# A change to a kernel

A Trainium2 kernel in raw Bass. Each change is traced through the code before it is run; then its result is given, and at the end why.

## The inputs

From the reference program:

~~~python
kernel_name = 'mk_gnn_resnorm_d4_gnn_r8_45e1c8'
~~~

The reference program's inputs, by name, type and shape:

~~~text
x: float32 [6250, 128]
src: int32 [106250]
dst: int32 [106250]
L0_gnn_W: float32 [128, 128]
L0_gnn_att_src: float32 [4, 32]
L0_gnn_att_dst: float32 [4, 32]
L0_gnn_bias: float32 [128]
L1_gnn_W1: float32 [128, 128]
L1_gnn_b1: float32 [128]
L1_gnn_W2: float32 [128, 1]
L1_gnn_b2: float32 [1]
L1_gnn_W4: float32 [128, 128]
L1_gnn_b4: float32 [128]
L2_gnn_Wq: float32 [128, 128]
L2_gnn_Wk: float32 [128, 128]
L2_gnn_Wv: float32 [128, 128]
L2_gnn_W_gcn: float32 [128, 128]
L2_gnn_b_gcn: float32 [128]
L2_gnn_W_lin: float32 [128, 128]
L2_gnn_b_lin: float32 [128]
L3_gnn_eps: float32 []
L3_gnn_W1: float32 [128, 128]
L3_gnn_b1: float32 [128]
L3_gnn_g1: float32 [128]
L3_gnn_be1: float32 [128]
L3_gnn_W2: float32 [128, 128]
L3_gnn_b2: float32 [128]
L3_gnn_g2: float32 [128]
L3_gnn_be2: float32 [128]
~~~

## The kernel

This version passes the check below. Parts that the changes do not touch are left out, as marked.

~~~python
import numpy as np
from contextlib import ExitStack
import concourse.bass as bass
from concourse import mybir
P = 128
N = 6250
E = 106250
D = 128
H = 4
HC = D // H
NB = -(-N // P)
LAST = N - (NB - 1) * P
CB = 7
NCH = NB // CB
TILES = -(-E // P)
BT = 4
RB = 4
RT = RB * BT
ITERS = -(-TILES // RT)
IC = -(-(ITERS + 1) * RT // P)
TPAD = IC * P
FULL = E // P
REST = E - FULL * P
SLOPE = 0.2
ALPHA, BETA = 0.6, 0.4
LN_EPS = 1e-5
# ... lines 27 to 38 stand in the diff
AX = mybir.AxisListType
class Chain:
    def __init__(self, eng, sem):
        self.eng, self.sem, self.n, self.i, self.per = eng, sem, 0, None, 0
    def enter(self, i, per):
        self.i, self.per, self.start = i, per, self.n
# ... lines 45 to 47 left out
    def mark(self, ins):
        ins.then_inc(self.sem, 1)
        self.n += 1
    def wait(self):
        self.eng.wait_ge(self.sem, self.n if self.i is None else self.i * self.per + self.n)
# ... lines 53 to 59 stand in the diff
            return ctx.enter_context(nc.sbuf_tensor(name, shape, dt))
        def sem(name):
            return ctx.enter_context(nc.semaphore(name))
        X = sb("X", [P, NB, D])
        AB = sb("AB", [P, NB + 1, WAB])
        sums = sb("sums", [P, NB + 1, WS])
        selfw = sb("selfw", [P, NB, H])
        valid = sb("valid", [P, NB])
        dinv = sb("dinv", [P, NB])
        ABf = AB[:, :, :].rearrange("p b c -> p (b c)")
# ... lines 70 to 88 stand in the diff
        wB = sb("wB", [P, 2 * D])
        wX = sb("wX", [P, 2 * D + 2])
# ... lines 91 to 93 left out
        row = {k: sb(f"row_{k}", [P, D]) for k in ("bias", "b1", "w2", "b4", "blin")}
        col = {k: sb(f"col_{k}", [P, 1]) for k in
# ... lines 96 to 99 left out
        relv = sb("relv", [P, IC, P])
# ... lines 101 to 114 left out
        bank = [ctx.enter_context(nc.psum_tensor(f"bank{i}", [P, 512], F32)) for i in range(8)]
# ... lines 116 to 125 left out
        def chunk(t, c, of=slice(None)):
            return t[:, bass.ds(c * CB, CB), of]
        def table_rows(l, c):
            return table[l].rearrange("(b p) c -> p b c", p=P)[:, bass.ds(c * CB, CB), :]
        def first_blocks(eng, tile, count):
            return nc.values_load_multi_w_load_instructions(
                blk[0:1, bass.ds(tile, count)], engines=[eng.engine], min_val=0, max_val=NB - 1,
                skip_runtime_bounds_check_because="every dst is below N")[1]
# ... lines 134 to 136 left out
            eng.sem_inc(S("gate" + str(eng.engine)[-4:]), 1)
        def normalise(dve, seq, nb, S, k, mask, to=lambda j: res[:, j, :]):
# ... lines 139 to 157 left out
        NORM = 3 * CB + 1
        def prepare():
            def S(name):
                return sem("prep", name)
# ... lines 162 to 180 left out
            with nc.Block() as block:
                @block.sync
                def _(sp):
                    sp.wait_ge(S("filled"), 1)
                    t0 = (IC - 1) * P
                    for v, name in ((dst_t, "dst"), (src_t, "src")):
                        e = a[name]
                        sp.dma_start(v[:, 0:IC - 1, :], e[0:t0 * P].rearrange("(c p e) -> p c e", p=P, e=P)).then_inc(S("idx"), 16)
# ... lines 189 to 201 stand in the diff
                    seq.mark(pool.memset(dst_t[:, IC - 1, :], FAR))
                    seq.mark(pool.memset(src_t[:, IC - 1, :], 0))
                    seq.mark(pool.memset(blk[:, :], 0))
                    seq.link(pool.memset(X[:, NB - 1, :], 0.0))
                    pool.sem_inc(S("filled"), 1)
                    seq.mark(pool.memset(ident[:, :], 0.0))
                    seq.mark(pool.memset(hmask[:, :], 1.0))
# ... lines 209 to 214 stand in the diff
                                                base=0, pattern=[[-1, P]], channel_multiplier=1))
                    seq.mark(pool.affine_select(out=valid[:, NB - 1:NB], in_=valid[:, NB - 1:NB], compare_op=ALU.is_ge,
                                                fill=0.0, base=LAST - 1, pattern=[[0, 1]], channel_multiplier=-1))
                    seq.link(pool.affine_select(out=hmask[:, :], in_=hmask[:, :], compare_op=ALU.is_ge, fill=0.0,
                                                base=0, pattern=[[-HC, H]], channel_multiplier=1))
                    seq.link(pool.affine_select(out=hmask[:, :], in_=hmask[:, :], compare_op=ALU.is_ge, fill=0.0,
                                                base=HC - 1, pattern=[[HC, H]], channel_multiplier=-1))
# ... lines 222 to 228 stand in the diff
                        act.dma_start(to, of).then_inc(S("w"), 16)
                    act.wait_ge(S("w"), 16 * len(loads))
                    act.sem_inc(S("weights"), 1)
                    act.wait_ge(S("wt"), 1)
                    act.activation(W["t"][:, :], bank[4][:, 0:P], ACT.Copy).then_inc(S("wt_sb"), 1)
                    act.activation(W["qT"][:, :], bank[4][:, P:2 * P], ACT.Copy).then_inc(S("wt_sb"), 1)
                    act.activation(W["kT"][:, :], bank[4][:, 2 * P:3 * P], ACT.Copy).then_inc(S("wt_sb"), 1)
# ... lines 236 to 261 left out
                def _(dve):
# ... lines 263 to 267 left out
                    seq.link(dve.tensor_copy(firstf[:, :], firsti[:, :]))
                    seq.mark(dve.tensor_copy(src_f, src_t))
# ... lines 270 to 275 stand in the diff
                    dve.wait_ge(S("weights"), 1)
                    seq.mark(dve.tensor_scalar(att[:, 0:H], hmask[:, :], col["as"][:, :], None, op0=ALU.mult))
                    seq.mark(dve.tensor_scalar(att[:, H:2 * H], hmask[:, :], col["ad"][:, :], None, op0=ALU.mult))
                    seq.link(dve.tensor_scalar(W["gram"][:, :], ones[:, :], col["bg"][:, :], None, op0=ALU.mult))
                    dve.sem_inc(S("att"), 1)
                    for j in range(2 * IC):
                        dve.wait_ge(S("turned"), min(4 * (j // 4) + 4, 2 * IC))
# ... lines 283 to 287 left out
        def project():
            def S(name):
                return sem("proj", name)
            with nc.Block() as block:
                @block.tensor
                def _(pe):
                    pe.sem_inc(S("turned"), 1)
# ... lines 295 to 321 left out
                def _(dve):
# ... lines 323 to 330 left out
                    a_s, a_d = AB[:, 0:NB, D:D + H], AB[:, 0:NB, D + H:D + 2 * H]
# ... lines 332 to 345 left out
                    seq.link(dve.tensor_tensor(own[:, :, :], own[:, :, :], AB[:, 0:NB, D + 2 * H:D + 3 * H], ALU.subtract))
                    dve.sem_inc(S("selfz"), 1)
                @block.sync
# ... lines 349 to 357 stand in the diff
                    in_offset=bass.IndirectOffsetOnAxis(ap=index, axis=0)).then_inc(S(f"landed{q}"), 16)
            for q in range(RB):
                for k in range(BT):
                    gather(q, k, srcI[:, q * BT + k:q * BT + k + 1])
# ... lines 362 to 374 stand in the diff
            act.activation(idx[:, q * BT:(q + 1) * BT], srcI[:, bass.ds(i * RT + (q + RB) * BT, BT)],
                           ACT.Copy).then_inc(S("staged"), 1)
        def mark_nodes(dve, S, tile, k):
            dve.tensor_scalar(onehot[:, k, :], iota[:, :], relF[:, bass.ds(tile, 1)], None,
                              op0=ALU.is_equal).then_inc(S("hot"), 1)
        def add_sums(dve, S, tile, k, block, width):
            dve.wait_ge(S("summed"), tile + 1)
            dve.wait_ge(S("added"), tile + 2)
            to = sums[:, bass.ds(block, 2), 0:width]
            dve.tensor_tensor(to, to, bank[4 + k % 2][:, 0:2 * width].rearrange("p (b c) -> p b c", b=2),
                              ALU.add).then_inc(S("added"), 1)
        def sum_tile(pe, S, tile, k, value, width):
            pe.wait_ge(S("added"), tile + 1)
            for b in range(2):
# ... lines 389 to 486 stand in the diff
            with nc.Block() as block:
                @block.vector
# ... lines 489 to 495 stand in the diff
                        seq.link(dve.tensor_tensor(for_heads, chunk(AB, c, slice(0, D)).rearrange("p b (h c) -> p b h c", h=H),
# ... lines 497 to 502 stand in the diff
                        seq.link(dve.scalar_tensor_tensor(tmp[:, :, :], tmp[:, :, :], 0.0, chunk(X, c), op0=ALU.max, op1=ALU.add))
                        dve.wait_ge(S("turned"), c * CB + 1)
                        dve.wait_ge(S("kept"), c + 1)
                        normalise(dve, seq, CB, S, c + 1, valid[:, bass.ds(c * CB, CB)])
                        dve.sem_inc(S("res"), 1)
                        seq.leave(NCH)
# ... lines 509 to 522 stand in the diff
                    with pe.Fori(0, NCH) as c:
                        pe.wait_ge(S("res"), c + 1)
                        pe.transpose(bank[0][:, 0:P], res[:, 0, :], ident[:, :]).then_inc(S("turned"), 1)
                        for j in range(CB):
                            if j + 1 < CB:
                                t = pe.transpose(bank[(j + 1) % 2][:, 0:P], res[:, j + 1, :], ident[:, :])
                                t.then_inc(S("turned"), 1)
# ... lines 530 to 534 left out
                def _(act):
                    act.sem_inc(S("ab"), 2)
                    with act.Fori(0, NCH) as c:
# ... lines 538 to 542 left out
                        for j in range(CB):
                            act.wait_ge(S("turned"), c * CB + j + 2)
                            act.activation(xT[:, j % 2, :], bank[j % 2][:, 0:P], ACT.Copy).then_inc(S("xT"), 1)
                            if j:
                                to_ab(j - 1)
                        to_ab(CB - 1)
                @block.sync
# ... lines 550 to 558 stand in the diff
                return sem("e1", name)
# ... lines 560 to 651 stand in the diff
            with nc.Block() as block:
# ... lines 653 to 660 stand in the diff
                        seq.enter(c, 5 + NORM + 1)
                        def per_node(t):
                            return t.unsqueeze(2).broadcast_to([P, CB, D]) if len(t.shape) == 2 else t.broadcast_to([P, CB, D])
                        r4 = chunk(AB, c, slice(D, 2 * D))
                        seq.link(dve.scalar_tensor_tensor(tmp[:, :, :], chunk(sums, c, slice(D, D + 1)).broadcast_to([P, CB, D]), 1.0, chunk(X, c),
# ... lines 666 to 672 stand in the diff
                        dve.wait_ge(S("kept"), c + 1)
                        normalise(dve, seq, CB, S, c + 1, valid[:, bass.ds(c * CB, CB)])
                        dve.sem_inc(S("res"), 1)
                        seq.link(dve.tensor_tensor(r4, res[:, :, :], dinv[:, bass.ds(c * CB, CB)].unsqueeze(2).broadcast_to([P, CB, D]), ALU.mult))
                        dve.sem_inc(S("scaled"), 1)
                        seq.leave(NCH)
                @block.gpsimd
                def _(pool):
                    pool.sem_inc(S("kept"), 1)
                    with pool.Fori(0, NCH) as c:
                        pool.wait_ge(S("sums_used"), c + 1)
                        pool.tensor_copy(chunk(sums, c), zeros(CB, WS)).then_inc(S("cleared"), 1)
                        pool.wait_ge(S("res"), c + 1)
                        pool.tensor_copy(chunk(X, c), res[:, :, :]).then_inc(S("kept"), 1)
                    pool.wait_ge(S("kept"), NCH + 1)
                    pool.wait_ge(S("cleared"), NCH)
# ... lines 689 to 704 left out
                def _(act):
                    act.wait_ge(S("deg"), 1)
                    act.activation(dinv[:, :], dinv[:, :], ACT.Sqrt, bias=ones[:, 0:1]).then_inc(S("rootdeg"), 1)
                    with act.Fori(0, NCH) as c:
                        roots(act, CB, S, c + 1)
                @block.sync
                def _(sp):
                    with sp.Fori(0, NCH) as c:
                        sp.wait_ge(S("scaled"), c + 1)
                        sp.dma_start(table_rows(2, c), chunk(AB, c, slice(D, 2 * D))).then_inc(S("stored"), 16)
                    sp.wait_ge(S("stored"), 16 * NCH)
        def plain_edge_loops(S, l, before_pe, before_act, before_dve):
# ... lines 717 to 723 stand in the diff
                    with pe.Fori(0, ITERS) as i:
                        for q in range(RB):
                            t0, m = i * RT + q * BT, (q % 2) * BT
                            pe.wait_ge(S(f"landed{q}"), (i + 1) * 16 * BT)
                            for k in range(BT):
                                pe.wait_ge(S("hot"), t0 + k + 1)
                                sum_tile(pe, S, t0 + k, m + k, rows[:, q * BT + k, 0:D], D)
                @block.scalar
                def _(act):
                    before_act(act)
                    with act.Fori(0, ITERS) as i:
                        for q in range(RB):
                            act.wait_ge(S(f"landed{q}"), (i + 1) * 16 * BT)
                            stage_indices(act, S, i, q)
                @block.vector
                def _(dve):
                    before_dve(dve)
                    dve.sem_inc(S("added"), 2)
# ... lines 742 to 750 stand in the diff
        def edges2():
            def S(name):
                return sem("e2", name)
# ... lines 754 to 768 left out
                pe.sem_inc(S("turned"), 1)
# ... lines 770 to 833 left out
            def S(name):
                return sem("n2", name)
# ... lines 836 to 864 left out
                        pool.tensor_copy(chunk(sums, c), zeros(CB, WS)).then_inc(S("cleared"), 1)
# ... lines 866 to 871 left out
                    pe.sem_inc(S("turned"), 1)
# ... lines 873 to 882 left out
                def _(act):
                    with act.Fori(0, NCH) as c:
                        for j in range(CB):
                            act.wait_ge(S("turned"), c * CB + j + 2)
                            act.activation(xT[:, j % 2, :], bank[j % 2][:, 0:P], ACT.Copy).then_inc(S("xT"), 1)
                        roots(act, CB, S, c + 1)
                @block.sync
                def _(sp):
                    with sp.Fori(0, NCH) as c:
                        sp.wait_ge(S("kept"), c + 2)
                        sp.dma_start(table_rows(3, c), chunk(X, c)).then_inc(S("stored"), 16)
                    sp.wait_ge(S("stored"), 16 * NCH)
# ... lines 895 to 898 left out
        def nodes3():
            def S(name):
                return sem("n3", name)
# ... lines 902 to 907 left out
            with nc.Block() as block:
# ... lines 909 to 946 left out
                    pe.sem_inc(S("turned"), 1)
# ... lines 948 to 974 left out
                def _(pool):
                    pool.sem_inc(S("done"), 2)
                @block.scalar
                def _(act):
# ... lines 979 to 985 left out
                    def product(layer):
                        def step(m, width, b):
                            act.wait_ge(S("p" + layer), m + 1)
                            act.activation(HT[1][:, bass.ds(m * FM, width)], bank[2 + b][:, 0:width], ACT.Identity,
                                           bias=col["lb" + layer][:, :]).then_inc(S("y" + layer), 1)
# ... lines 991 to 995 left out
                    def relu1(m, width, b):
                        act.activation(HT[0][:, bass.ds(m * FM, width)], HT[1][:, bass.ds(m * FM, width)], ACT.Relu,
                                       bias=bnmv[:, 5:6], scale=bnmv[:, 4:5]).then_inc(S("relu1"), 1)
# ... lines 999 to 1001 left out
                    def relu2(m, width, b):
                        act.wait_ge(S("back"), m + 1)
                        act.activation(relu[b].rearrange("p k f -> p (k f)")[:, 0:width], HT[1][:, bass.ds(m * FM, width)], ACT.Relu,
                                       bias=bnmv[:, 5:6], scale=bnmv[:, 4:5]).then_inc(S("relu2"), 1)
# ... lines 1006 to 1008 left out
                def _(sp):
                    with sp.Fori(0, NFM) as m:
                        sp.wait_ge(S("done"), m + 3)
                        sp.dma_start(out[0:NFM * FM].rearrange("(b p) c -> p b c", p=P)[:, bass.ds(m * 4, 4), :],
                                     X[:, bass.ds(m * 4, 4), :]).then_inc(S("wrote"), 16)
                    sp.wait_ge(S("done"), NFM + 3)
                    sp.dma_start(out[NFM * FM:N], X[0:FREST, NB - 1, :]).then_inc(S("wrote"), 16)
                    sp.wait_ge(S("wrote"), 16 * (NFM + 1))
# ... lines 1017 to 1031 left out
def kernel(**inputs):
# ... lines 1033 to 1035 left out
    arrays, args = {}, {}
    for name in INPUTS:
        v = np.ascontiguousarray(inputs[name])
        v = v.reshape(v.shape or (1,))
# ... lines 1040 to 1045 stand in the diff
~~~

## The check

Each version is built for the chip and then run in the instruction-level simulator with its race detector on. The run must end, and the outputs must be finite and agree with the reference within bounds. A version can fail by a data race, a semaphore race, a deadlock, NaN or inf, wrong values, a read of memory that it has not written, or a refusal by the build. The simulator fills memory that was never written with NaN and refuses most reads of bytes that still belong to an earlier tile.

## Change 1, to the kernel above

~~~diff
--- before.py
+++ after.py
@@ -27,12 +27,13 @@
 BN_EPS = 1e-5
 RANGE = 60.0
 FAR = 30000
-WS = D + H
+WS = D + H + 1
 WAB = 2 * D
 FM = 512
 NFM = N // FM
 FREST = N - NFM * FM
 F32 = mybir.dt.float32
+BF16 = mybir.dt.bfloat16
 I32 = mybir.dt.int32
 ALU = mybir.AluOpType
 ACT = mybir.ActivationFunctionType
@@ -53,7 +54,7 @@
     def link(self, ins):
         self.mark(ins)
         self.wait()
-def gnn(nc, a, out, table):
+def gnn(nc, a, out, table, rel):
     ctx = ExitStack()
     with ctx:
         def sb(name, shape, dt=F32):
@@ -70,19 +71,24 @@
         HT = [ABf[:, 0:NB * P], ABf[:, NB * P:2 * NB * P]]
         srcI = sb("srcI", [P, TPAD], I32)
         relF = sb("relF", [P, TPAD])
-        blk = sb("blk", [1, TPAD], I32)
+        blk = sb("blk", [1, BT + TPAD], I32)
+        relB = sb("relB", [P, RB, BT * P], BF16)
         idx = sb("idx", [P, RT], I32)
         onehot = sb("onehot", [P, 2 * BT, 2 * P])
-        onehotT = sb("onehotT", [P, BT, 2, P])
-        rows = sb("rows", [P, RT, 2 * D])
+        onehotT = sb("onehotT", [P, 2, 2, BT * P])
+        dist = sb("dist", [P, 2, 2 * P])
+        rows = sb("rows", [P, RT, 2 * D + 1])
         msg = sb("msg", [P, 2 * BT, WS])
         diff = sb("diff", [P, 2, BT, D])
-        prod = sb("prod", [P, D])
+        minus = sb("minus", [P, BT])
         score = sb("score", [P, 2, BT, H])
         logit = sb("logit", [P, 2, BT])
         ident = sb("ident", [P, P])
         ones = sb("ones", [P, P])
         iota = sb("iota", [P, 2 * P])
+        node = sb("node", [P, 2])
+        degree = sb("degree", [P, NB])
+        relb = sb("relb", [P, IC, P], BF16)
         hmask = sb("hmask", [P, H])
         eps_ln = sb("eps_ln", [P, 1])
         wA = sb("wA", [P, D + 2 * H])
@@ -189,13 +195,15 @@
                         sp.dma_start(v[0:FULL - t0, IC - 1, :], e[t0 * P:FULL * P].rearrange("(p e) -> p e", e=P)).then_inc(S("idx"), 16)
                         sp.dma_start(v[FULL - t0:FULL - t0 + 1, IC - 1, 0:REST],
                                      e[FULL * P:E].rearrange("(p e) -> p e", p=1)).then_inc(S("idx"), 16)
-                    sp.dma_start(blk[0:1, 0:FULL], a["dst"][0:FULL * P].rearrange("(t e) -> e t", e=P)[0:1, :],
+                    sp.dma_start(blk[0:1, BT:BT + FULL], a["dst"][0:FULL * P].rearrange("(t e) -> e t", e=P)[0:1, :],
                                  allow_slow_non_contiguous=True).then_inc(S("first"), 16)
-                    sp.dma_start(blk[0:1, FULL:FULL + 1],
+                    sp.dma_start(blk[0:1, BT + FULL:BT + FULL + 1],
                                  a["dst"][FULL * P:FULL * P + 1].rearrange("(p e) -> p e", p=1)).then_inc(S("first"), 16)
                     sp.dma_start(X[:, 0:NB - 1, :], a["x"][0:(NB - 1) * P].rearrange("(b p) c -> p b c", p=P)).then_inc(S("x"), 16)
                     sp.dma_start(X[0:LAST, NB - 1, :], a["x"][(NB - 1) * P:N]).then_inc(S("x"), 16)
-                    sp.wait_ge(S("x"), 32)
+                    sp.wait_ge(S("relb"), 1)
+                    sp.dma_start(rel.rearrange("(c p e) -> p c e", p=P, e=P), relb[:, :, :]).then_inc(S("x"), 16)
+                    sp.wait_ge(S("x"), 48)
                 @block.gpsimd
                 def _(pool):
                     seq = Chain(pool, S("pool"))
@@ -209,6 +217,8 @@
                     seq.mark(pool.memset(valid[:, :], 1.0))
                     seq.mark(pool.memset(ones[:, :], 1.0))
                     seq.mark(pool.memset(eps_ln[:, :], LN_EPS))
+                    seq.mark(pool.iota(node[:, :], pattern=[[P, 2]], base=0, channel_multiplier=1,
+                                       allow_small_or_imprecise_dtypes=True))
                     seq.link(pool.iota(iota[:, :], pattern=[[1, 2 * P]], base=0, channel_multiplier=0,
                                        allow_small_or_imprecise_dtypes=True))
                     seq.mark(pool.affine_select(out=ident[:, :], in_=ident[:, :], compare_op=ALU.not_equal, fill=1.0,
@@ -222,7 +232,8 @@
                     pool.sem_inc(S("consts"), 1)
                     seq.mark(pool.memset(sums[:, :, :], 0.0))
                     seq.mark(pool.memset(AB[:, NB, :], 0.0))
-                    seq.link(pool.memset(msg[:, :, D:D + H], 1.0))
+                    seq.mark(pool.memset(rows[:, :, 2 * D:2 * D + 1], 1.0))
+                    seq.link(pool.memset(msg[:, :, WS - 1:WS], 1.0))
                 @block.scalar
                 def _(act):
                     for to, of in loads:
@@ -270,6 +281,7 @@
                     seq.link(dve.tensor_tensor(relv[:, :, :], dst_t, firstf[:, :].unsqueeze(2).broadcast_to([P, IC, P]),
                                                ALU.subtract))
                     dve.sem_inc(S("tof"), 1)
+                    dve.tensor_copy(relb[:, :, :], relv[:, :, :]).then_inc(S("relb"), 1)
                     dve.wait_ge(S("first"), 32)
                     seq.mark(dve.tensor_scalar(blk[:, :], blk[:, :], 7, None, op0=ALU.logical_shift_right))
                     dve.wait_ge(S("consts"), 1)
@@ -349,9 +361,9 @@
                 def _(sp):
                     with sp.Fori(0, NCH) as c:
                         sp.wait_ge(S("out_free"), 2 + (c + 1) * CB)
-                        sp.dma_start(table_rows(0, c), chunk(AB, c, slice(0, WS))).then_inc(S("stored"), 16)
+                        sp.dma_start(table_rows(0, c), chunk(AB, c, slice(0, D + H))).then_inc(S("stored"), 16)
                     sp.wait_ge(S("stored"), 16 * NCH)
-        def gather_all(pool, l, S, width, taken, extra):
+        def gather_all(pool, l, S, width, taken, before, extra):
             def gather(q, k, index):
                 pool.indirect_dma_start(
                     out=rows[:, q * BT + k, 0:width], out_offset=None, in_=table[l],
@@ -362,13 +374,13 @@
             with pool.Fori(1, ITERS) as i:
                 for q in range(RB):
                     pool.wait_ge(S("staged"), i * RB + q - (RB - 1))
-                    pool.wait_ge(taken, i * RT + q * BT - (RT - BT))
+                    pool.wait_ge(taken, i * RT + q * BT - (RT - BT) + before)
                     pass_gate(pool, S)
                     for k in range(BT):
                         gather(q, k, idx[:, q * BT + k:q * BT + k + 1])
             if extra:
                 pool.wait_ge(S("staged"), ITERS * RB - (RB - 1))
-                pool.wait_ge(taken, ITERS * RT - (RT - BT))
+                pool.wait_ge(taken, ITERS * RT - (RT - BT) + before)
                 for k in range(BT):
                     gather(0, k, idx[:, k:k + 1])
         def stage_indices(act, S, i, q):
@@ -389,98 +401,132 @@
                 m = pe.matmul(bank[4 + k % 2][:, b * width:(b + 1) * width], onehot[:, k, b * P:(b + 1) * P],
                               value, start=True, stop=True)
             m.then_inc(S("summed"), 1)
-        def turn(pe, k):
-            pe.transpose(bank[k % 2][:, 0:P], onehot[:, k, 0:P], ident[:, :])
-            return pe.transpose(bank[k % 2][:, P:2 * P], onehot[:, k, P:2 * P], ident[:, :])
-        def take_turned(act, k):
-            return act.activation(onehotT[:, k % BT, :, :],
-                                  bank[k % 2][:, 0:2 * P].rearrange("p (b e) -> p b e", b=2), ACT.Copy)
+        def load_rel(sp, S):
+            def load(s, q):
+                sp.dma_start(relB[:, q, :], rel[bass.ds(s * BT * P, BT * P)].partition_broadcast(P)).then_inc(S(f"rel{q}"), 16)
+            for q in range(RB):
+                load(q, q)
+            with sp.Fori(1, ITERS) as i:
+                for q in range(RB):
+                    sp.wait_ge(S("hotT"), i * RB + q - (RB - 1))
+                    load(i * RB + q, q)
+            for q in range(2):
+                sp.wait_ge(S("hotT"), ITERS * RB + q - (RB - 1))
+                load(ITERS * RB + q, q)
+        def mark_edges(dve, S, s, q, rounds):
+            dve.wait_ge(S(f"rel{q}"), rounds * 16)
+            if not isinstance(s, int) or s > 1:
+                dve.wait_ge(S("spread"), (s - 1) * BT)
+            for b in range(2):
+                t = dve.tensor_scalar(onehotT[:, q % 2, b, :], relB[:, q, :], node[:, b:b + 1], None, op0=ALU.is_equal)
+            t.then_inc(S("hotT"), 1)
+        def spread(pe, S, s, q, blocks, columns, width):
+            pe.wait_ge(S("hotT"), s + 1)
+            for k in range(BT):
+                for b in range(2):
+                    t = pe.matmul(bank[q % 2][:, k * width:(k + 1) * width], onehotT[:, q % 2, b, k * P:(k + 1) * P],
+                                  AB[:, bass.ds(blocks[k] + b, 1), columns].rearrange("p o c -> p (o c)"),
+                                  start=(b == 0), stop=(b == 1))
+                t.then_inc(S("spread"), 1)
+        def distance(act, S, t0, k):
+            act.wait_ge(S("hot"), t0 + k + 1)
+            act.activation(dist[:, k % 2, :], iota[:, :], ACT.Abs, scale=-1.0,
+                           bias=relF[:, bass.ds(t0 + k, 1)]).then_inc(S("dist"), 1)
+        def sum_in_bank(pe, S, k, hot, value, width):
+            for b in range(2):
+                m = pe.matmul(bank[4 + k][:, b * width:(b + 1) * width], hot[b], value, start=True, stop=True)
+            m.then_inc(S("summed"), 1)
+        def sum_zeros(pe, S, width):
+            for k in range(BT):
+                sum_in_bank(pe, S, k, [ident[:, :]] * 2, iota[:, 0:1].broadcast_to([P, width]), width)
+        def add_tile(dve, S, after, k, block, width):
+            dve.wait_ge(S("summed"), after + 1)
+            dve.wait_ge(S("added"), after + 1)
+            to = sums[:, bass.ds(block, 2), 0:width]
+            dve.tensor_tensor(to, to, bank[4 + k][:, 0:2 * width].rearrange("p (b c) -> p b c", b=2),
+                              ALU.add).then_inc(S("added"), 1)
         def edges0():
             def S(name):
                 return sem("e0", name)
+            spread_columns = slice(D + H, D + 3 * H)
             with nc.Block() as block:
                 @block.gpsimd
                 def _(pool):
-                    gather_all(pool, 0, S, WS, S("msgs"), False)
+                    gather_all(pool, 0, S, D + H, S("msgs"), 0, True)
+                @block.sync
+                def _(sp):
+                    load_rel(sp, S)
                 @block.tensor
                 def _(pe):
-                    def spread(m, k, blks):
-                        for b in range(2):
-                            t = pe.matmul(bank[2 + m][:, k * 2 * H:(k + 1) * 2 * H], onehotT[:, k, b, :],
-                                          AB[:, bass.ds(blks[k] + b, 1), D + H:D + 3 * H].rearrange("p o c -> p (o c)"),
-                                          start=(b == 0), stop=(b == 1))
-                        t.then_inc(S("spread"), 1)
-                    blks = first_blocks(pe, 0, BT)
-                    for k in range(BT):
-                        pe.wait_ge(S("hot"), k + 1)
-                        if k >= 2:
-                            pe.wait_ge(S("hotT"), k - 1)
-                        turn(pe, k).then_inc(S("turned"), 1)
-                    for k in range(BT):
-                        pe.wait_ge(S("hotT"), k + 1)
-                        spread(0, k, blks)
+                    sum_zeros(pe, S, WS)
+                    blks = first_blocks(pe, BT, 2 * BT)
+                    for q in range(2):
+                        spread(pe, S, q, q, blks[q * BT:(q + 1) * BT], spread_columns, 2 * H)
                     with pe.Fori(0, ITERS) as i:
+                        first = first_blocks(pe, i * RT + 3 * BT, RT)
                         for q in range(RB):
                             t0, m = i * RT + q * BT, (q % 2) * BT
-                            blks = first_blocks(pe, t0 + BT, BT)
+                            pe.wait_ge(S("scored"), i * RB + q + 1)
+                            spread(pe, S, i * RB + q + 2, q, first[q * BT:(q + 1) * BT], spread_columns, 2 * H)
                             for k in range(BT):
-                                pe.wait_ge(S("hot"), t0 + BT + k + 1)
-                                pe.wait_ge(S("hotT"), t0 + BT + k - 1)
-                                turn(pe, (BT - m) + k).then_inc(S("turned"), 1)
-                                if k >= 1:
-                                    pe.wait_ge(S("hotT"), t0 + BT + k)
-                                    spread(1 - q % 2, k - 1, blks)
-                            pe.wait_ge(S("hotT"), t0 + 2 * BT)
-                            spread(1 - q % 2, BT - 1, blks)
-                            for k in range(BT):
+                                pe.wait_ge(S("hot"), t0 + k + 3)
                                 pe.wait_ge(S("msgs"), t0 + k + 1)
-                                sum_tile(pe, S, t0 + k, m + k, msg[:, m + k, :], WS)
+                                pe.wait_ge(S("added"), t0 + k + 2)
+                                sum_in_bank(pe, S, k, [onehot[:, m + k, b * P:(b + 1) * P] for b in range(2)], msg[:, m + k, :], WS)
                 @block.scalar
                 def _(act):
-                    for k in range(BT):
-                        act.wait_ge(S("turned"), k + 1)
-                        take_turned(act, k).then_inc(S("hotT"), 1)
+                    def weights_and_onehot(s, q):
+                        m = (q % 2) * BT
+                        act.wait_ge(S("scored"), s + 1)
+                        if not isinstance(s, int):
+                            act.wait_ge(S("summed"), s * BT)
+                        act.activation(msg[:, m:m + BT, D:D + H], score[:, q % 2, :, :], ACT.Exp).then_inc(S("weighed"), 1)
+                        distance(act, S, s * BT, 0)
+                        for k in range(BT):
+                            if k + 1 < BT:
+                                distance(act, S, s * BT, k + 1)
+                            act.wait_ge(S("dist"), s * BT + k + 1)
+                            act.activation(onehot[:, m + k, :], dist[:, k % 2, :], ACT.Relu, scale=-1.0,
+                                           bias=ones[:, 0:1]).then_inc(S("hot"), 1)
+                    act.sem_inc(S("hot"), 2)
+                    weights_and_onehot(0, 0)
                     with act.Fori(0, ITERS) as i:
                         for q in range(RB):
-                            m = (q % 2) * BT
-                            act.wait_ge(S("scored"), i * RB + q + 1)
-                            act.activation(msg[:, m:m + BT, D:D + H], score[:, q % 2, :, :], ACT.Exp).then_inc(S("weighed"), 1)
+                            weights_and_onehot(i * RB + q + 1, (q + 1) % RB)
                             stage_indices(act, S, i, q)
-                            for k in range(BT):
-                                tile = i * RT + (q + 1) * BT + k
-                                act.wait_ge(S("turned"), tile + 1)
-                                act.wait_ge(S("spread"), tile - BT + 1)
-                                take_turned(act, k).then_inc(S("hotT"), 1)
                 @block.vector
                 def _(dve):
-                    dve.sem_inc(S("added"), 2)
+                    dve.sem_inc(S("added"), 1)
                     seq = Chain(dve, S("dve"))
-                    for k in range(BT):
-                        mark_nodes(dve, S, k, k)
+                    def scores(s, q, rounds):
+                        sc, a_s = score[:, q % 2, :, :], rows[:, q * BT:(q + 1) * BT, D:D + H]
+                        of_dst = bank[q % 2][:, 0:BT * 2 * H].rearrange("p (k c) -> p k c", k=BT)
+                        dve.wait_ge(S("spread"), s * BT + BT)
+                        dve.wait_ge(S(f"landed{q}"), rounds * 16 * BT)
+                        seq.link(dve.tensor_tensor(sc, a_s, of_dst[:, :, 0:H], ALU.add))
+                        seq.link(dve.scalar_tensor_tensor(sc, sc, SLOPE, sc, op0=ALU.mult, op1=ALU.max))
+                        dve.tensor_tensor(sc, sc, of_dst[:, :, H:2 * H], ALU.subtract).then_inc(S("scored"), 1)
+                    mark_edges(dve, S, 0, 0, 1)
+                    mark_edges(dve, S, 1, 1, 1)
+                    scores(0, 0, 1)
                     with dve.Fori(0, ITERS) as i:
                         seq.enter(i, 2 * RB)
+                        first = first_blocks(dve, i * RT, RT)
                         for q in range(RB):
                             t0, m = i * RT + q * BT, (q % 2) * BT
-                            blks = first_blocks(dve, t0, BT)
-                            got = rows[:, q * BT:(q + 1) * BT, :]
-                            sc = score[:, q % 2, :, :]
-                            of_dst = bank[2 + q % 2][:, 0:BT * 2 * H].rearrange("p (k c) -> p k c", k=BT)
-                            dve.wait_ge(S("spread"), t0 + BT)
-                            dve.wait_ge(S(f"landed{q}"), (i + 1) * 16 * BT)
-                            seq.link(dve.tensor_tensor(sc, got[:, :, D:D + H], of_dst[:, :, 0:H], ALU.add))
-                            seq.link(dve.scalar_tensor_tensor(sc, sc, SLOPE, sc, op0=ALU.mult, op1=ALU.max))
-                            dve.tensor_tensor(sc, sc, of_dst[:, :, H:2 * H], ALU.subtract).then_inc(S("scored"), 1)
-                            for k in range(BT):
-                                mark_nodes(dve, S, t0 + BT + k, (BT - m) + k)
+                            mark_edges(dve, S, i * RB + q + 2, (q + 2) % RB, i + (1 if q + 2 < RB else 2))
+                            scores(i * RB + q + 1, (q + 1) % RB, i + (1 if q + 1 < RB else 2))
                             dve.wait_ge(S("weighed"), i * RB + q + 1)
                             for k in range(BT):
                                 w = msg[:, m + k, D:D + H].unsqueeze(2).broadcast_to([P, H, HC])
                                 dve.tensor_tensor(msg[:, m + k, 0:D].rearrange("p (h c) -> p h c", h=H),
-                                                  got[:, k, 0:D].rearrange("p (h c) -> p h c", h=H), w,
+                                                  rows[:, q * BT + k, 0:D].rearrange("p (h c) -> p h c", h=H), w,
                                                   ALU.mult).then_inc(S("msgs"), 1)
-                            for k in range(BT):
-                                add_sums(dve, S, t0 + k, m + k, blks[k], WS)
+                                add_tile(dve, S, t0 + k, k, first[q * BT + k], WS)
                         seq.leave(ITERS)
+                    blks = first_blocks(dve, ITERS * RT, BT)
+                    for k in range(BT):
+                        add_tile(dve, S, ITERS * RT + k, k, blks[k], WS)
         def nodes0():
             def S(name):
                 return sem("n0", name)
@@ -489,7 +535,7 @@
                 def _(dve):
                     seq = Chain(dve, S("dve"))
                     with dve.Fori(0, NCH) as c:
-                        seq.enter(c, 7 + NORM)
+                        seq.enter(c, 8 + NORM)
                         acc, w0 = chunk(sums, c, slice(0, D)), chunk(selfw, c)
                         seq.mark(dve.tensor_tensor(den, chunk(sums, c, slice(D, D + H)), w0, ALU.add))
                         for_heads = tmp[:, :, :].rearrange("p b (h c) -> p b h c", h=H)
@@ -497,6 +543,7 @@
                                                    w0.unsqueeze(3).broadcast_to([P, CB, H, HC]), ALU.mult))
                         seq.mark(dve.reciprocal(den, den))
                         seq.link(dve.tensor_tensor(tmp[:, :, :], tmp[:, :, :], acc, ALU.add))
+                        seq.link(dve.tensor_copy(degree[:, bass.ds(c * CB, CB)].unsqueeze(2), chunk(sums, c, slice(WS - 1, WS))))
                         dve.sem_inc(S("sums_used"), 1)
                         seq.link(dve.tensor_tensor(for_heads, for_heads, den.unsqueeze(3).broadcast_to([P, CB, H, HC]), ALU.mult))
                         seq.link(dve.tensor_tensor(tmp[:, :, :], tmp[:, :, :], row["bias"][:, :].unsqueeze(1).broadcast_to([P, CB, D]), ALU.add))
@@ -509,14 +556,13 @@
                 @block.gpsimd
                 def _(pool):
                     pool.sem_inc(S("kept"), 1)
-                    pool.memset(msg[:, :, D + 1:D + 2], 1.0).then_inc(S("cleared"), 1)
                     with pool.Fori(0, NCH) as c:
                         pool.wait_ge(S("sums_used"), c + 1)
                         pool.tensor_copy(chunk(sums, c), zeros(CB, WS)).then_inc(S("cleared"), 1)
                         pool.wait_ge(S("res"), c + 1)
                         pool.tensor_copy(chunk(X, c), res[:, :, :]).then_inc(S("kept"), 1)
                     pool.wait_ge(S("kept"), NCH + 1)
-                    pool.wait_ge(S("cleared"), NCH + 1)
+                    pool.wait_ge(S("cleared"), NCH)
                 @block.tensor
                 def _(pe):
                     pe.sem_inc(S("turned"), 1)
@@ -550,9 +596,9 @@
                 def _(sp):
                     with sp.Fori(0, NCH) as c:
                         sp.wait_ge(S("kept"), c + 2)
-                        sp.dma_start(table_rows(1, c)[:, :, 0:D], chunk(X, c)).then_inc(S("stored"), 16)
+                        sp.dma_start(table_rows(1, c)[:, :, D:2 * D], chunk(X, c)).then_inc(S("stored"), 16)
                         sp.wait_ge(S("ab"), 2 + (c + 1) * CB)
-                        sp.dma_start(table_rows(1, c)[:, :, D:2 * D], chunk(AB, c, slice(0, D))).then_inc(S("stored"), 16)
+                        sp.dma_start(table_rows(1, c)[:, :, 0:D], chunk(AB, c, slice(0, D))).then_inc(S("stored"), 16)
                     sp.wait_ge(S("stored"), 2 * 16 * NCH)
         def edges1():
             def S(name):
@@ -560,92 +606,85 @@
             with nc.Block() as block:
                 @block.gpsimd
                 def _(pool):
-                    gather_all(pool, 1, S, 2 * D, S("msgs"), True)
+                    gather_all(pool, 1, S, 2 * D, S("summed"), BT, True)
+                @block.sync
+                def _(sp):
+                    load_rel(sp, S)
                 @block.tensor
                 def _(pe):
-                    def spread(m, k, block):
-                        for b in range(2):
-                            t = pe.matmul(bank[2 + m][:, k * D:(k + 1) * D], onehotT[:, k, b, :],
-                                          AB[:, bass.ds(block + b, 1), 0:D].rearrange("p o c -> p (o c)"),
-                                          start=(b == 0), stop=(b == 1))
-                        t.then_inc(S("spread"), 1)
-                    blks = first_blocks(pe, 0, BT)
-                    for k in range(BT):
-                        pe.wait_ge(S("hot"), k + 1)
-                        if k >= 2:
-                            pe.wait_ge(S("hotT"), k - 1)
-                        turn(pe, k).then_inc(S("turned"), 1)
+                    sum_zeros(pe, S, D + 1)
+                    blks = first_blocks(pe, BT, 2 * BT)
                     pe.wait_ge(S("b1"), 1)
-                    for k in range(BT):
-                        pe.wait_ge(S("hotT"), k + 1)
-                        spread(0, k, blks[k])
-                        pe.wait_ge(S("hot"), BT + k + 1)
-                        pe.wait_ge(S("hotT"), BT + k - 1)
-                        turn(pe, BT + k).then_inc(S("turned"), 1)
+                    for q in range(2):
+                        spread(pe, S, q, q, blks[q * BT:(q + 1) * BT], slice(0, D), D)
                     with pe.Fori(0, ITERS) as i:
+                        first = first_blocks(pe, i * RT + 3 * BT, RT)
                         for q in range(RB):
                             t0, m = i * RT + q * BT, (q % 2) * BT
-                            blks = first_blocks(pe, t0 + BT, BT)
+                            pe.wait_ge(S("scored"), t0 + BT)
+                            spread(pe, S, i * RB + q + 2, q, first[q * BT:(q + 1) * BT], slice(0, D), D)
                             for k in range(BT):
-                                pe.wait_ge(S("hotT"), t0 + BT + k + 1)
-                                spread(1 - q % 2, k, blks[k])
-                            for k in range(BT):
-                                pe.wait_ge(S("msgs"), t0 + k + 1)
-                                sum_tile(pe, S, t0 + k, m + k, msg[:, m + k, 0:D + 2], D + 2)
-                                pe.wait_ge(S("hot"), t0 + 2 * BT + k + 1)
-                                pe.wait_ge(S("hotT"), t0 + 2 * BT + k - 1)
-                                turn(pe, m + k).then_inc(S("turned"), 1)
+                                pe.wait_ge(S("hot"), t0 + k + 3)
+                                pe.wait_ge(S("added"), t0 + k + 2)
+                                sum_in_bank(pe, S, k, [onehot[:, m + k, b * P:(b + 1) * P] for b in range(2)],
+                                            rows[:, q * BT + k, D:2 * D + 1], D + 1)
                 @block.scalar
                 def _(act):
-                    for k in range(2 * BT):
-                        act.wait_ge(S("turned"), k + 1)
-                        if k >= BT:
-                            act.wait_ge(S("spread"), k - BT + 1)
-                        take_turned(act, k).then_inc(S("hotT"), 1)
+                    def gates_and_onehot(s, q):
+                        m = (q % 2) * BT
+                        gate = score[:, q % 2, :, 0]
+                        distance(act, S, s * BT, 0)
+                        act.wait_ge(S("scored"), s * BT + BT)
+                        act.activation(gate, logit[:, q % 2, :], ACT.Sigmoid, bias=col["b2"][:, :]).then_inc(S("gated"), 1)
+                        distance(act, S, s * BT, 1)
+                        act.wait_ge(S("gated"), 2 * s + 1)
+                        act.activation(minus[:, :], gate, ACT.Copy, scale=-1.0).then_inc(S("gated"), 1)
+                        act.wait_ge(S("gated"), 2 * s + 2)
+                        if not isinstance(s, int):
+                            act.wait_ge(S("summed"), s * BT)
+                        for k in range(BT):
+                            if k >= 1 and k + 1 < BT:
+                                distance(act, S, s * BT, k + 1)
+                            act.wait_ge(S("dist"), s * BT + k + 1)
+                            act.activation(onehot[:, m + k, :], dist[:, k % 2, :], ACT.Relu, scale=minus[:, k:k + 1],
+                                           bias=gate[:, k:k + 1]).then_inc(S("hot"), 1)
+                    act.sem_inc(S("hot"), 2)
+                    gates_and_onehot(0, 0)
                     with act.Fori(0, ITERS) as i:
                         for q in range(RB):
-                            m = (q % 2) * BT
-                            act.wait_ge(S("scored"), i * RT + (q + 1) * BT)
-                            act.activation(msg[:, m:m + BT, D:D + 1], logit[:, q % 2, :].unsqueeze(2), ACT.Sigmoid,
-                                           bias=col["b2"][:, :]).then_inc(S("gated"), 1)
-                            act.wait_ge(S("gated"), i * RB + q + 1)
-                            for k in range(BT):
-                                act.activation(msg[:, m + k, 0:D], rows[:, q * BT + k, 0:D], ACT.Copy,
-                                               scale=msg[:, m + k, D:D + 1]).then_inc(S("msgs"), 1)
-                                tile = i * RT + (q + 2) * BT + k
-                                act.wait_ge(S("turned"), tile + 1)
-                                act.wait_ge(S("spread"), tile - BT + 1)
-                                take_turned(act, k).then_inc(S("hotT"), 1)
+                            gates_and_onehot(i * RB + q + 1, (q + 1) % RB)
                             stage_indices(act, S, i, q)
                 @block.vector
                 def _(dve):
-                    def logits(q, m, tiles, rounds):
-                        dve.wait_ge(S("spread"), tiles)
+                    dve.sem_inc(S("added"), 1)
+                    seq = Chain(dve, S("dve"))
+                    def logits(s, q, rounds):
+                        m = q % 2
+                        dve.wait_ge(S("spread"), s * BT + BT)
                         dve.wait_ge(S(f"landed{q}"), rounds * 16 * BT)
-                        seq.link(dve.tensor_tensor(diff[:, m, :, :], bank[2 + m][:, :].rearrange("p (k c) -> p k c", k=BT),
-                                                   rows[:, q * BT:(q + 1) * BT, D:2 * D], ALU.subtract))
+                        seq.link(dve.tensor_tensor(diff[:, m, :, :], bank[m][:, :].rearrange("p (k c) -> p k c", k=BT),
+                                                   rows[:, q * BT:(q + 1) * BT, 0:D], ALU.subtract))
                         for k in range(BT):
                             dve.scalar_tensor_tensor(diff[:, m, k, :], diff[:, m, k, :], 0.0, row["w2"][:, :], op0=ALU.max,
                                                      op1=ALU.mult, accum_out=logit[:, m, k:k + 1]).then_inc(S("scored"), 1)
-                    dve.sem_inc(S("added"), 2)
-                    seq = Chain(dve, S("dve"))
-                    for k in range(BT):
-                        mark_nodes(dve, S, k, k)
                     dve.tensor_tensor(AB[:, 0:NB, 0:D], AB[:, 0:NB, 0:D], row["b1"][:, :].unsqueeze(1).broadcast_to([P, NB, D]),
                                       ALU.add).then_inc(S("b1"), 1)
-                    for k in range(BT):
-                        mark_nodes(dve, S, BT + k, BT + k)
-                    logits(0, 0, BT, 1)
+                    mark_edges(dve, S, 0, 0, 1)
+                    mark_edges(dve, S, 1, 1, 1)
+                    logits(0, 0, 1)
                     with dve.Fori(0, ITERS) as i:
                         seq.enter(i, RB)
+                        first = first_blocks(dve, i * RT, RT)
                         for q in range(RB):
-                            t0, m = i * RT + q * BT, (q % 2) * BT
-                            blks = first_blocks(dve, t0, BT)
-                            logits((q + 1) % RB, 1 - q % 2, t0 + 2 * BT, i + (1 if q + 1 < RB else 2))
+                            t0 = i * RT + q * BT
+                            mark_edges(dve, S, i * RB + q + 2, (q + 2) % RB, i + (1 if q + 2 < RB else 2))
+                            logits(i * RB + q + 1, (q + 1) % RB, i + (1 if q + 1 < RB else 2))
                             for k in range(BT):
-                                add_sums(dve, S, t0 + k, m + k, blks[k], D + 2)
-                                mark_nodes(dve, S, t0 + 2 * BT + k, m + k)
+                                add_tile(dve, S, t0 + k, k, first[q * BT + k], D + 1)
                         seq.leave(ITERS)
+                    blks = first_blocks(dve, ITERS * RT, BT)
+                    for k in range(BT):
+                        add_tile(dve, S, ITERS * RT + k, k, blks[k], D + 1)
         def nodes1():
             def S(name):
                 return sem("n1", name)
@@ -653,8 +692,7 @@
                 @block.vector
                 def _(dve):
                     seq = Chain(dve, S("dve"))
-                    gates, degree = sums[:, 0:NB, D], sums[:, 0:NB, D + 1]
-                    dve.tensor_copy(dinv[:, :], degree).then_inc(S("deg"), 1)
+                    dve.tensor_copy(dinv[:, :], degree[:, :]).then_inc(S("deg"), 1)
                     dve.wait_ge(S("rootdeg"), 1)
                     seq.link(dve.reciprocal(dinv[:, :], dinv[:, :]))
                     with dve.Fori(0, NCH) as c:
@@ -666,7 +704,7 @@
                                                           op0=ALU.add, op1=ALU.mult))
                         seq.mark(dve.tensor_tensor(tmp[:, :, :], tmp[:, :, :], chunk(sums, c, slice(0, D)), ALU.subtract))
                         seq.link(dve.tensor_tensor(r4, r4, row["b4"][:, :].unsqueeze(1).broadcast_to([P, CB, D]), ALU.add))
-                        seq.link(dve.tensor_tensor(r4, r4, chunk(sums, c, slice(D + 1, D + 2)).broadcast_to([P, CB, D]), ALU.mult))
+                        seq.link(dve.tensor_tensor(r4, r4, degree[:, bass.ds(c * CB, CB)].unsqueeze(2).broadcast_to([P, CB, D]), ALU.mult))
                         dve.sem_inc(S("sums_used"), 1)
                         seq.link(dve.tensor_tensor(tmp[:, :, :], tmp[:, :, :], r4, ALU.add))
                         dve.wait_ge(S("gram_free"), c + 1)
@@ -717,7 +755,7 @@
             with nc.Block() as block:
                 @block.gpsimd
                 def _(pool):
-                    gather_all(pool, l, S, D, S("summed"), False)
+                    gather_all(pool, l, S, D, S("summed"), 0, False)
                 @block.tensor
                 def _(pe):
                     before_pe(pe)
@@ -742,9 +780,10 @@
                     for k in range(BT):
                         mark_nodes(dve, S, k, k)
                     with dve.Fori(0, ITERS) as i:
+                        first = first_blocks(dve, BT + i * RT, RT)
                         for q in range(RB):
                             t0, m = i * RT + q * BT, (q % 2) * BT
-                            blks = first_blocks(dve, t0, BT)
+                            blks = first[q * BT:(q + 1) * BT]
                             for k in range(BT):
                                 mark_nodes(dve, S, t0 + BT + k, (BT - m) + k)
                                 add_sums(dve, S, t0 + k, m + k, blks[k], D)
@@ -1040,6 +1079,7 @@
         arrays["in_" + name] = v
         args[name] = nc.dram_tensor("in_" + name, v.shape, mybir.dt.from_np(v.dtype), kind="ExternalInput").ap()
     out = nc.dram_tensor("out_x", (N, D), F32, kind="ExternalOutput").ap()
-    tables = [nc.dram_tensor(f"table{l}", (NB * P, w), F32).ap() for l, w in enumerate((WS, 2 * D, D, D))]
-    gnn(nc, args, out, tables)
+    tables = [nc.dram_tensor(f"table{l}", (NB * P, w), F32).ap() for l, w in enumerate((D + H, 2 * D, D, D))]
+    rel = nc.dram_tensor("rel", (TPAD * P,), BF16).ap()
+    gnn(nc, args, out, tables, rel)
     return run_bass_kernel_spmd(nc, [arrays], core_ids=[0]).results[0]["out_x"]
~~~

### Trace

1. Hunks in diff order.
- Constants: WS 132→133; BF16 added.
- `gnn` gains `rel`, a DRAM tensor.
- Buffers: blk [1,900], relB, onehotT [P,2,2,512], dist, rows row 257, minus, node, degree, relb; prod goes.
- prepare: blk shifted by BT; relb cast to bf16 and stored; semaphores relb and x (48); node iota; ones in `rows[:,:,256]` and msg column 132.
- project and gather_all: width D+H; a `before` offset; extra gathers in edges0.
- Helpers: load_rel, mark_edges, spread, distance, sum_in_bank, add_tile.
- edges0 rewritten: banks 0, 1 and 4-7; semaphores rel0-3, hotT, spread, scored, weighed, dist, hot, msgs, summed, added.
- nodes0: degree copy, 8+NORM; a memset removed; table1 halves swapped.
- edges1 rewritten: the gate enters onehot; logit, score and minus are used.
- nodes1 reads degree; plain loops read blocks 16 at a time.

2. Sizes: NB=49, TILES=831, ITERS=52, RT=16, TPAD=896. The largest block read starts at 51*16+12 and takes 16, ending at 844, below 900. The last rel load is s=209, ending at 107520, below 114688. relF is read up to 835. Bounds hold. The SBUF total cannot be formed, since lines 101 to 114 are left out.

3. Is rel the right order and precision? `dst_t[p,c,e]` is edge (c*128+p)*128+e, and the store `(c p e) -> p c e` puts it at the same flat index. Values inside the two-block window are 0..255, exact in bf16; FAR stays far away. relv is linked before the cast, `S("relb")` precedes the store, and `sp.wait_ge(S("x"), 48)` needs all three DMAs. Closed.

4. edges0, shifted sums. sum_zeros makes summed 4; `iota[:, 0:1]` is 0, so the product is zero. add_tile(after=t0+k) uses blk[t0+k], which is tile t0+k-4, and the sum stored in bank 4+k is that tile. PE waits added ≥ t0+k+2, with 1 seeded: exactly the add that frees the bank. The tail adds tiles 828..831. Widths 2*133=266 and 2*129=258 fit in 512. Closed.

5. edges0, score reuse. DVE scores(s) overwrites score[s%2], which Exp(s-2) reads. The preceding trip did `dve.wait_ge(S("weighed"), i * RB + q + 1)`, which gives s-1, so Exp(s-2) is complete. Closed by that wait. msg and onehot slots: ACT waits summed ≥ 4s, that is 4 zeros plus groups to s-2. Closed.

6. edges0 progress and the remaining slots. mark_edges(s) waits spread ≥ 4(s-1), freeing onehotT[s%2]. spread(s) into bank s%2 waits scored ≥ s-1. Gather s waits msgs ≥ 4(s-3). dist: hot seeded 2, and distance(t) waits t+1, so Relu(t-2) is done. Each wait in trip n is met by work that precedes it in another engine's trip n or earlier. The extra gather makes landed0 reach 53*64, which scores(208) needs. The b=0 mark carries no increment, but b=1 follows it on the same queue; the Trainium skill calls VectorE's queue strict FIFO, and in-order completion there is assumed, not stated, for this pair. No cycle is found.

7. nodes0 has one extra link and 8+NORM, so the count agrees. "cleared" loses one increment and its wait loses one. Degree is column 132 of sums, the sum of msg's ones, and the copy is linked before `sums_used`. Table1 now holds AB first and X second; edges1 reads 0:D for the difference and D:2D+1 for the sum, whose last column is 1. Consistent. Whether a hidden view overlaps rows cannot be seen.

8. edges1, gate arithmetic: Relu(gate - gate*dist) gives gate at distance 0 and 0 from distance 1 on. minus has one slot; before it is rewritten, `distance(act, S, s * BT, 1)` waits hot ≥ 4s+2, so every earlier Relu is complete. Closed. rows: gather s waits summed ≥ 4s-8 = 4+4(s-4)+4, so group s-4 has been summed. Closed.

9. edges1, logit reuse. ACT reads it in `act.activation(gate, logit[:, q % 2, :], ACT.Sigmoid, ...)`; DVE writes it through `accum_out=logit[:, m, k:k + 1]`. With two slots, does anything make logits(s) wait for Sigmoid(s-2)? There is no counterpart of the `weighed` wait, and DVE never waits on gated or hot in this block. An ordering would have to come indirectly.

10. First reuse, logits(2) writing logit[:,0] after Sigmoid(0). DVE runs logits(0), then trip 0: mark_edges(2), logits(1) and add_tile after=0..3. Those adds wait summed ≥ 1..4, which the four zero sums alone satisfy; zero sums depend on no ACT work. Trip 1 (i=0, q=1): mark_edges(3) waits rel3 ≥ 16 and spread ≥ 8, met by the prologue spreads. logits(2) waits spread ≥ 12 and landed2 ≥ 64.
- spread(2) on PE in trip 0 stands before its group-0 sums; it waits `scored` ≥ 4 and hotT ≥ 3, both incremented by DVE.
- landed2 is from the initial gathers on srcI, with no staged wait.
- rel3 is the initial load.
So logits(2) can run with no ACT instruction finished. Sigmoid(0) waits only scored ≥ 4, and nothing puts it before that write.

11. A middle trip: logits(n+1) runs in trip n. The previous adds needed summed ≤ 4n, that is sums to group n-2, so Relu and Sigmoid up to n-2. PE's spread(n+1) follows group n-2's sums and adds nothing later. Gather n+1 waits staged ≥ n-2, which follows gates(n-2). Sigmoid(n-1), the reader of the slot, is one group short on every path. The removed code was safe because DVE added group n-1 itself before the write, through msgs and gated; moving the adds one group later lost that order.

12. plain_edge_loops: `first_blocks(dve, BT + i * RT, RT)` restores the offset. Consistent.

13. One fault is found: unordered DVE accumulator writes and ACT reads of logit in edges1, present from the second trip on every schedule. If ACT were late enough, values would be wrong too, but the missing order comes first. Nothing before edges1 showed a failure. The forecast is a data race reported on logit.

Verdict before the run: it fails with a data race (chance of passing: 9 in 100).

### Result

The version failed with a data race.

~~~text
RaceCondition: Single-core race (core 0)
WRITE(logit) without proper synchronization with prior op READ(logit) which is Activation instruction #2288, but this WRITE is only synchronized with Activation instructions through #2286.
Prior Instruction I-3245 : ACT Activation wait:S[e1_scored]>=4 out=[dt.float32@score_set:[[32, 128], [4, 4]]] in=[dt.float32@logit_set:[[8, 128], [1, 4]], dt.float32@col_b2_set:[[1, 128], [1, 1]], 1, 0] func=ActivationFunctionType.Sigmoid  update:S[e1_gated]++1
Current Instruction I-3674 : DVE TensorScalarPtr wait:S[e1_dve]>=R[DVE_tmp_3671] out=[dt.float32@diff_set:[[1024, 128], [1, 128]], dt.float32@logit_set:[[8, 128], [1, 1]]] in=[dt.float32@diff_set:[[1024, 128], [1, 128]], 0, dt.float32@row_w2_set:[[128, 128], [1, 128]]] op0=AluOpType.max reverse0=False op1=AluOpType.mult reverse1=False apply_transpose=False is_tensor_scalar_addr=False is_scalar_tensor_tensor=True is_tensor_tensor_scan=False negate_second_output=False  update:S[e1_scored]++1
~~~

## Trying a fix

Step 10 found this: I-3245, waiting `e1_scored` >= 4, is Sigmoid(0), Activation #2288, and the write I-3674 is ordered only through #2286. With two slots, a repair must order DVE behind Sigmoid(n) before logits(n+2), as `weighed` does in edges0.

~~~diff
--- before.py
+++ after.py
@@ -680,4 +680,5 @@
                             mark_edges(dve, S, i * RB + q + 2, (q + 2) % RB, i + (1 if q + 2 < RB else 2))
                             logits(i * RB + q + 1, (q + 1) % RB, i + (1 if q + 1 < RB else 2))
+                            dve.wait_ge(S("gated"), 2 * (i * RB + q) + 1)
                             for k in range(BT):
                                 add_tile(dve, S, t0 + k, k, first[q * BT + k], D + 1)
~~~

Each group raises `gated` twice, so 2n+1 means Sigmoid(n) is done before logits(n+2) reuses its slot. Sigmoid(n) needs logits(n) and, through earlier Relus, sums to group n-3, whose adds precede trip n; no cycle appears. The uncounted Copy increment follows ACT's own wait for 2n+1, so no semaphore race is expected. Left-out lines and blocks after edges1, not yet exercised, carry the remaining risk. Chance of passing: 84 in 100.

The patched version passed the check.

The run confirms that the wait on `gated` removes the race on `logit` and that no other failure appears in the simulator; the patched version was not run on a chip. The patch cures the fault. It gives up an overlap: the adds of trip n and the `mark_edges` of the next trip also wait for Sigmoid(n). Inside `logits`, just before the `accum_out` writes, is another place for such a wait, for groups from 2 on.

## Why change 1 failed

The deciding rule is that engines order shared memory only through semaphores, as the Trainium skill's big-picture page says. Before the change DVE added group s-2 before `logits(s)`, and that sum stood behind `msgs` and `gated`, so the adds protected both slots of `logit`.

On a chip. The Sigmoid could be harmed when ACT runs late: it would read a later group's logits. Not run.

The trace in hindsight. Steps 9 to 11 decided it, by the right cause. Step 10's counts hold: summed 1 to 4, spread 12, scored 4, hotT 3. Step 11's lag is right too. The trace named no second fault.

To carry over. When a pipeline's consumer is delayed, recount for each reused buffer slot which wait proves the old reader finished, because a wait that covered that reader before may now cover fewer groups.
